# A change to a kernel

A Trainium2 kernel in raw Bass. Each change is traced through the code before it is run; then its result is given, and at the end why.

## The inputs

The reference program's inputs, by name, type and shape:

~~~text
L0_attn_x: float32 [4, 1024, 128]
L0_attn_qkv_w: float32 [128, 16, 192]
L0_attn_qkv_b: float32 [16, 192]
L0_attn_out_w: float32 [16, 64, 128]
L0_attn_out_b: float32 [128]
L0_ffn_w_gate: int32 [384, 128]
L0_ffn_w_up: int32 [384, 128]
L0_ffn_w_down: int32 [128, 384]
L1_attn_ln_w: float32 [128]
L1_attn_ln_b: float32 [128]
L1_attn_w_slow: float32 [128, 3088]
L1_attn_w_out: float32 [1024, 128]
L1_ffn_Wg: float32 [128, 8]
L1_ffn_W1: float32 [8, 128, 256]
L1_ffn_b1: float32 [8, 256]
L1_ffn_W2: float32 [8, 256, 128]
L1_ffn_b2: float32 [8, 128]
~~~

## The kernel

This version passes the check below. Parts that the changes do not touch are left out, as marked.

~~~python
from contextlib import ExitStack
import concourse.bass as bass
from concourse import mybir
F32 = mybir.dt.float32
F32R = mybir.dt.float32r
BF16 = mybir.dt.bfloat16
I32 = mybir.dt.int32
ALU = mybir.AluOpType
ACT = mybir.ActivationFunctionType
AX = mybir.AxisListType
P = 128
E = 128
B, S = 4, 1024
ROWS = S // P
H, D = 16, 64
PAIRS = H // 2
HID = 384
NHID = HID // P
X, XH, NXB = 8, 256, 2
TOP = 2
QG = 2
GB = ROWS // QG
EPS = 1e-5
# ... lines 24 to 30 stand in the diff
def flips_before(qb):
    return qb if qb < GB else GB + 2 * (qb - GB)
def block_kernel(nc, x, qkv_w, qkv_b, out_w, out_b, w_gate, w_up, w_down, ln_w, ln_b, w_slow, w_out,
                 Wg, W1, b1, W2, b2, out):
    top = ExitStack()
    with top:
        def sem(name):
            return top.enter_context(nc.semaphore(name))
# ... lines 39 to 42 left out
        pair = [psum("pair0", [P, 1024]), psum("pair1", [P, 1024])]
# ... lines 44 to 48 left out
        columns = sbuf("columns", [P, COLUMNS])
        minus_half = sbuf("minus_half", [P, ROWS])
        eps = sbuf("eps", [P, ROWS])
        slow_sb = sbuf("slow_sb", [P, 3, H * D])
        beta_w = sbuf("beta_w", [P, H])
        wout_sb = sbuf("wout_sb", [P, PAIRS, E])
# ... lines 55 to 57 left out
        kept = pair, flip, accum, misc, x1, ident, columns, minus_half, eps
        late = slow_sb, beta_w, wout_sb, wg_sb, b2_sb, late_loaded
        layer0(nc, sem, sbuf, kept, x, qkv_w, qkv_b, out_w, out_b, w_gate, w_up, w_down, ln_w, ln_b,
               w_slow, w_out, Wg, b1, b2, late)
        layer1(nc, sem, sbuf, kept, W1, W2, late, out)
# ... lines 63 to 69 stand in the diff
            return sbuf(name, shape, dt, ctx)
        ident_bf = sb("ident_bf", [P, P], BF16)
        mask = sb("mask", [P, P], BF16)
        stage = sb("stage", [COLUMNS, P])
        outb_bc = sb("outb_bc", [P, E])
        bv_bc = sb("bv_bc", [P, H * D])
        outw_sb = sb("outw_sb", [P, PAIRS, E])
# ... lines 77 to 79 left out
        xn_all = sb("xn_all", [P, B, ROWS, E])
        xn = sb("xn", [P, ROWS, E])
        xnT = sb("xnT", [P, S])
# ... lines 83 to 93 stand in the diff
        recip = sb("recip", [P, 2 * GB])
        recip_x = sb("recip_x", [P, 2 * GB, D])
        recip_T = sb("recip_T", [P, 512])
        probs = sb("probs", [P, 2, 2, S])
        probs_T = sb("probs_T", [P, 2, ROWS, 512])
        att_T = sb("att_T", [P, PAIRS, S])
        act_gate = sb("act_gate", [P, S])
        hid_T = sb("hid_T", [P, NHID, S])
        raw = att_T[:, 0:2, :].rearrange("p a b -> p (a b)").bitcast(I32)[:, 0:3 * HID] \
# ... lines 103 to 109 stand in the diff
        x_loaded, pair_loaded, q_scaled = sem("x_loaded"), sem("pair_loaded"), sem("q_scaled")
        ident_made, mask_made, const_step = sem("ident_made"), sem("mask_made"), sem("const_step")
        ints_scaled, setup_flipped, setup_copied = sem("ints_scaled"), sem("setup_flipped"), sem("setup_copied")
        bq_scaled, dve_step = sem("bq_scaled"), sem("dve_step")
        var_ready, rstd_ready, pool_step = sem("var_ready"), sem("rstd_ready"), sem("pool_step")
# ... lines 115 to 121 stand in the diff
        flip0_kept, flip1_kept = sem("flip0_kept"), sem("flip1_kept")
        recip_step, recip_ready = sem("recip_step"), sem("recip_ready")
        recip_flipped, recipT_kept = sem("recip_flipped"), sem("recipT_kept")
        pv_ready, att_kept = sem("pv_ready"), sem("att_kept")
        gate_ready, up_ready, silu_ready, hid_kept = sem("gate_ready"), sem("up_ready"), sem("silu_ready"), sem("hid_kept")
# ... lines 127 to 133 stand in the diff
            half = 512 * (qb % 2) if qb < GB else 0
            return slice(half, half + P * (qb + 1))
        with nc.Block() as block:
            @block.sync
            def _(sp):
                with sp.Fori(0, B) as b:
                    sp.dma_start(x1[:, bass.ds(b, 1), :, :].rearrange("p a r e -> p (a r) e"), x_v[b]).then_inc(x_loaded, 16)
                for w, src in enumerate((w_gate, w_up)):
                    sp.dma_start(raw[:, w, :].rearrange("p (j e) -> p j e", j=NHID),
# ... lines 143 to 151 stand in the diff
                sp.dma_start(bv_bc[:].rearrange("p (h d) -> p h d", h=H),
                             qkv_b[:, 2 * D:3 * D].unsqueeze(0).broadcast_to([P, H, D])).then_inc(small_loaded, 16)
                with sp.Fori(0, B) as b:
# ... lines 155 to 162 stand in the diff
                pool.memset(ident[:], 0.0).then_inc(const_step, 1)
                pool.wait_ge(const_step, 1)
                pool.affine_select(out=ident[:], in_=ident[:], compare_op=ALU.not_equal, fill=1.0, base=0,
                                   pattern=[[-1, P]], channel_multiplier=1).then_inc(ident_made, 1)
                pool.memset(minus_half[:], -0.5).then_inc(const_step, 1)
                pool.memset(mask[:], 0.0).then_inc(const_step, 1)
                pool.wait_ge(const_step, 3)
                pool.affine_select(out=mask[:], in_=mask[:], compare_op=ALU.is_ge, fill=MASKED, base=0,
                                   pattern=[[-1, P]], channel_multiplier=1).then_inc(mask_made, 1)
                pool.wait_ge(ident_made, 1)
                pool.tensor_copy(ident_bf[:], ident[:]).then_inc(mask_made, 1)
                for b in range(B):
                    pool.wait_ge(var_ready, b + 1)
                    pool.tensor_tensor(rstd[:, b, :], mv[:, b, :, 1], eps[:], ALU.add).then_inc(pool_step, 1)
                    pool.wait_ge(pool_step, b + 1)
                    pool.tensor_tensor(rstd[:, b, :], rstd[:, b, :], minus_half[:], ALU.pow).then_inc(rstd_ready, 1)
                with pool.Fori(0, B) as b:
                    pool.wait_ge(xn_ready, b + 1)
                    pool.wait_ge(xn_flipped1, b + CREDIT)
                    pool.wait_ge(consts_made, 2)
# ... lines 183 to 191 stand in the diff
                                       x1[:, bass.ds(b, 1), :, :].rearrange("p a r e -> p (a r) e"),
                                       outb_bc[:].unsqueeze(1).broadcast_to([P, ROWS, E]), ALU.add).then_inc(xob_ready, 1)
            @block.scalar
            def _(act):
# ... lines 196 to 207 stand in the diff
                    act.activation(probs[:, h, qb % 2, 0:P * (qb + 1)], pair[h][:, columns_of(qb)], ACT.Exp,
                                   bias=neg_max[:, i:i + 1], accum_out=row_sum[:, i:i + 1]).then_inc(probs_ready, 1)
                def keep_flip(it, qb, h):
                    g, key0 = group(qb)
                    lo = 0 if g == 0 else GB
                    act.wait_ge(flipped1, it * FLIPS + flips_before(qb) + (h if g else 0) + 1)
                    at = P * (qb % GB)
                    act.activation(probs_T[:, h, key0 + lo:key0 + qb + 1, at:at + P],
                                   flip[1][:, 0:P * (qb + 1 - lo)].rearrange("p (k q) -> p k q", q=P),
                                   ACT.Copy).then_inc(flip1_kept, 1)
                def keep_recip(it, g):
                    act.wait_ge(recip_flipped, it * QG + g + 1 + CREDIT)
                    act.wait_ge(att_kept, it * QG + g + CREDIT)
                    act.activation(recip_T[:], misc[:], ACT.Copy).then_inc(recipT_kept, 1)
                def begin(it):
                    for qb in range(2):
                        for h in range(2):
                            softmax(it, qb, h)
                def unit(it, n, more):
                    for qb in range(2):
                        keep_flip(it, qb, 1)
# ... lines 229 to 251 stand in the diff
                act.wait_ge(ints_loaded, 48)
                act.dma_start(outw_sb[:], out_w.rearrange("(n h) d e -> (h d) n e", h=2)).then_inc(outw_loaded, 16)
                slow_v = w_slow.rearrange("e (h f) -> e h f", h=H)
                for c in range(3):
                    act.dma_start(slow_sb[:, c, :].rearrange("p (h d) -> p h d", h=H),
                                  slow_v[:, :, c * D:(c + 1) * D]).then_inc(late_loaded, 16)
                act.dma_start(beta_w[:].unsqueeze(2), slow_v[:, :, 3 * D:3 * D + 1],
                              allow_slow_non_contiguous=True).then_inc(late_loaded, 16)
                act.dma_start(wout_sb[:], w_out.rearrange("(n p) e -> p n e", p=P)).then_inc(late_loaded, 16)
                act.dma_start(wg_sb[:], Wg).then_inc(late_loaded, 16)
                act.dma_start(b2_sb[:], b2).then_inc(late_loaded, 16)
# ... lines 263 to 271 stand in the diff
                        act.activation(act_gate[:], pair[0][:], ACT.Silu).then_inc(silu_ready, 1)
                    begin(b * PAIRS)
                    with act.Fori(0, PAIRS - 1) as n:
                        unit(b * PAIRS + n, n, True)
                    unit(b * PAIRS + PAIRS - 1, PAIRS - 1, False)
            @block.vector
            def _(dve):
                dve.sem_inc(flip0_kept, CREDIT)
                dve.sem_inc(att_kept, CREDIT)
                dve.sem_inc(hid_kept, CREDIT)
                dve.sem_inc(x1_kept, CREDIT)
                dve.memset(zero[:], 0.0).then_inc(consts_made, 1)
                dve.memset(scale_row[:], SCALE).then_inc(consts_made, 1)
# ... lines 285 to 298 left out
                with dve.Fori(0, B) as b:
                    dve.wait_ge(rstd_ready, b + 1)
                    for r in range(ROWS):
                        last = dve.tensor_scalar(xn_all[:, bass.ds(b, 1), r, :].rearrange("p a e -> p (a e)"),
                                                 x1[:, bass.ds(b, 1), r, :].rearrange("p a e -> p (a e)"),
                                                 mv[:, bass.ds(b, 1), r, 0:1].rearrange("p a e -> p (a e)"),
                                                 rstd[:, bass.ds(b, 1), r:r + 1].rearrange("p a e -> p (a e)"),
                                                 ALU.subtract, ALU.mult)
                    last.then_inc(xn_ready, 1)
                dve.wait_ge(setup_flipped, 1)
                dve.tensor_copy(gate_T[:], pair[0][:, 0:HID]).then_inc(setup_copied, 1)
                dve.tensor_copy(up_T[:], pair[0][:, HID:2 * HID]).then_inc(setup_copied, 1)
                dve.tensor_copy(down_T[:], pair[1][:, 0:HID]).then_inc(setup_copied, 1)
                dve.tensor_copy(columns[:], pair[1][:, 512:512 + COLUMNS]).then_inc(setup_copied, 1)
                dve.wait_ge(setup_copied, 4)
# ... lines 314 to 326 stand in the diff
                    dve.tensor_reduce(out=neg_max[:, i:i + 1], in_=pair[h][:, columns_of(qb)], axis=AX.X,
                                      op=ALU.max, negate=True).then_inc(max_ready, 1)
                def keep_flip(it, qb, h):
                    g, key0 = group(qb)
                    hi = qb + 1 if g == 0 else GB
                    dve.wait_ge(flipped0, it * FLIPS + flips_before(qb) + (h if g else 0) + 1)
                    at = P * (qb % GB)
                    dve.tensor_copy(probs_T[:, h, key0:key0 + hi, at:at + P],
                                    flip[0][:, 0:P * hi].rearrange("p (k q) -> p k q", q=P)).then_inc(flip0_kept, 1)
                def invert(it, g):
                    dve.wait_ge(probs_ready, it * SCORES + 2 * GB * (g + 1) + CREDIT)
                    dve.wait_ge(recip_flipped, it * QG + g + CREDIT)
                    dve.reciprocal(recip[:], row_sum[:, 2 * GB * g:2 * GB * (g + 1)]).then_inc(recip_step, 1)
                    dve.wait_ge(recip_step, it * QG + g + 1)
                    dve.tensor_copy(recip_x[:], recip[:].unsqueeze(2).broadcast_to([P, 2 * GB, D])).then_inc(recip_ready, 1)
                def normalise(it, n, g):
                    dve.wait_ge(recipT_kept, it * QG + g + 1 + CREDIT)
                    dve.wait_ge(pv_ready, it * QG + g + 1)
                    dve.tensor_tensor(att_T[:, bass.ds(n, 1), 512 * g:512 * (g + 1)].rearrange("p a q -> p (a q)"),
                                      accum[:], recip_T[:], ALU.mult).then_inc(att_kept, 1)
                def first_maxima(it):
                    for qb in range(2):
                        for h in range(2):
                            maximum(it, qb, h)
                def keep_values(it, n, half):
                    if half == 0:
                        dve.wait_ge(low_weighed, it + CREDIT)
                    dve.wait_ge(v_made, 2 * it + half + 1 + CREDIT)
                    dve.tensor_tensor(v_sb[:, GB * half:GB * (half + 1), :],
                                      (flip[0], misc)[half][:].rearrange("p (r d) -> p r d", r=GB),
                                      bv_bc[:, bass.ds(n * 2 * D, 2 * D)].unsqueeze(1).broadcast_to([P, GB, 2 * D]),
                                      ALU.add).then_inc(v_kept, 1)
                def unit(it, n, more):
                    for qb in range(2):
                        keep_flip(it, qb, 0)
# ... lines 362 to 388 stand in the diff
                    if more:
                        keep_values(it + 1, n + 1, 1)
                def add_branches(b, f):
                    dve.wait_ge(xob_ready, b + 1)
                    dve.wait_ge(branch_ready, 2 * b + f + 1)
                    rows = x1[:, bass.ds(b, 1), GB * f:GB * (f + 1), :].rearrange("p a r e -> p (a r e)")
                    dve.tensor_tensor(rows, flip[f][:], rows, ALU.add).then_inc(x1_kept, 1)
                def batch(b, first):
                    dve.wait_ge(xn_flipped0, b + 1)
# ... lines 398 to 406 stand in the diff
                        dve.wait_ge(silu_ready, b * NHID + j + 1)
                        dve.wait_ge(up_ready, b * NHID + j + 1)
                        dve.tensor_tensor(hid_T[:, j, :], pair[1][:], act_gate[:], ALU.mult).then_inc(hid_kept, 1)
                        if j:
                            keep_values(b * PAIRS, 0, j - 1)
                    first_maxima(b * PAIRS)
                    with dve.Fori(0, PAIRS - 1) as n:
                        unit(b * PAIRS + n, n, True)
                    unit(b * PAIRS + PAIRS - 1, PAIRS - 1, False)
# ... lines 416 to 421 left out
            def _(pe):
                pe.sem_inc(v_made, CREDIT)
                pe.sem_inc(low_weighed, CREDIT)
                pe.sem_inc(xn_flipped1, CREDIT)
                pe.sem_inc(recip_flipped, CREDIT)
                pe.wait_ge(ident_made, 1)
                pe.wait_ge(ints_scaled, 1)
                pe.wait_ge(stage_loaded, 16 * 7)
                for w in range(2):
                    for j in range(NHID):
                        pe.transpose(pair[0][:, w * HID + j * P:w * HID + (j + 1) * P], raw_f[:, w, j * P:(j + 1) * P], ident[:])
                for j in range(NHID):
                    pe.transpose(pair[1][:, j * P:(j + 1) * P], raw_f[:, 2, j * P:(j + 1) * P], ident[:])
# ... lines 435 to 446 stand in the diff
                    if half:
                        pe.wait_ge(recipT_kept, it * QG + CREDIT)
                    for r in range(GB):
                        last = pe.matmul((flip[0], misc)[half][:, P * r:P * (r + 1)],
# ... lines 451 to 472 stand in the diff
                    todo = [(h, at0, 0, qb + 1)] if qb < GB else [(0, at0 + h, 0, GB), (1, at0 + h, GB, qb + 1)]
                    for f, before, lo, hi in todo:
                        pe.wait_ge((flip0_kept, flip1_kept)[f], before)
                        for k in range(lo, hi):
                            last = pe.transpose(flip[f][:, P * (k - lo):P * (k - lo + 1)],
                                                probs[:, h, qb % 2, P * k:P * (k + 1)], ident[:])
                        last.then_inc((flipped0, flipped1)[f], 1)
                def flip_recip(it, g):
# ... lines 481 to 483 left out
                    else:
                        pe.wait_ge(recipT_kept, it * QG + 1 + CREDIT)
                    for qb in range(GB):
# ... lines 487 to 489 left out
                def weigh(it, g, lo, hi):
                    keys, key0 = GB * (g + 1), group(g * GB)[1]
                    if lo == 0:
                        done = it * FLIPS + flips_before(GB * (g + 1)) + CREDIT
                        pe.wait_ge(flip0_kept, done)
                        pe.wait_ge(flip1_kept, done)
                        pe.wait_ge(att_kept, it * QG + g + CREDIT)
                    for k in range(lo, hi):
                        at = P * max(0, k - GB * g)
                        for h in range(2):
                            last = pe.matmul(accum[D * h:D * (h + 1), at:512], lhsT=v_sb[:, k, D * h:D * (h + 1)],
                                             rhs=probs_T[:, h, key0 + k, at:512], start=k == 0, stop=k == keys - 1)
                    if hi == keys:
                        last.then_inc(pv_ready, 1)
                    elif g:
# ... lines 505 to 543 stand in the diff
                        first_scores(it + 1)
                        project_values(it + 1, 0)
                    weigh(it, 1, GB, 2 * GB)
                    if more:
                        project_values(it + 1, 1)
                def sum_branches(b, lo, hi):
                    for r in range(lo, hi):
                        dst = flip[r // GB][:, P * (r % GB):P * (r % GB + 1)]
                        for n in range(PAIRS):
                            pe.matmul(dst, lhsT=att_T[:, n, P * r:P * (r + 1)], rhs=outw_sb[:, n, :], start=n == 0, stop=False)
                        for j in range(NHID):
                            last = pe.matmul(dst, lhsT=hid_T[:, j, P * r:P * (r + 1)], rhs=down_T[:, P * j:P * (j + 1)],
                                             start=False, stop=j == NHID - 1)
                        if r % GB == GB - 1:
                            last.then_inc(branch_ready, 1)
                def batch(b, first):
                    pe.wait_ge(xn_placed, b + 1)
                    if not first:
                        pe.wait_ge(probs_ready, b * PAIRS * SCORES + CREDIT)
                    for r in range(ROWS):
                        last = pe.transpose(pair[0][:, P * r:P * (r + 1)], xn[:, r, :], ident[:])
                        if r == GB - 1:
                            last.then_inc(xn_flipped0, 1)
                    last.then_inc(xn_flipped1, 1)
                    if not first:
                        pe.wait_ge(outw_loaded, 16)
                        pe.wait_ge(att_kept, b * PAIRS * QG + CREDIT)
                        sum_branches(b - 1, 0, GB)
# ... lines 572 to 589 stand in the diff
                                pe.wait_ge(hid_kept, b * NHID + j + CREDIT)
                            for half in range(2):
                                last = pe.matmul(pair[h][:, 512 * half:512 * (half + 1)], lhsT=w_T[:, P * j:P * (j + 1)],
                                                 rhs=xnT[:, 512 * half:512 * (half + 1)], start=True, stop=True)
                            last.then_inc((gate_ready, up_ready)[h], 1)
                        if j:
                            if j == 1:
                                pe.wait_ge(x1_kept, 2 * b + CREDIT)
                            project_values(b * PAIRS, j - 1)
                    pe.wait_ge(silu_ready, (b + 1) * NHID)
                    pe.wait_ge(hid_kept, (b + 1) * NHID + CREDIT)
                    first_scores(b * PAIRS)
                    with pe.Fori(0, PAIRS - 1) as n:
                        unit(b * PAIRS + n, True)
                    unit(b * PAIRS + PAIRS - 1, False)
# ... lines 605 to 607 left out
                pe.wait_ge(att_kept, B * PAIRS * QG + CREDIT)
                sum_branches(B - 1, 0, ROWS)
# ... lines 610 to 616 stand in the diff
    PRODS = 2 * B - 1
    SUMS = B - 1
# ... lines 619 to 622 left out
    with ctx:
        def sb(name, shape, dt=F32):
            return sbuf(name, shape, dt, ctx)
        w1_sb = sb("w1_sb", [P, X, XH])
        w2_sb = sb("w2_sb", [P, X, NXB, E])
# ... lines 628 to 644 left out
        score = sb("score", [P, B, X])
# ... lines 646 to 661 left out
        outs_T = sb("outs_T", [P, PAIRS, P])
        hid = sb("hid", [P, 2, NXB, B * P])
# ... lines 664 to 684 left out
        def rows_of(t):
            return x1[:, :, bass.ds(t, 1), :].rearrange("p s a e -> p s (a e)")
        def row_of(t, s):
            return x1[:, s, bass.ds(t, 1), :].rearrange("p a e -> p (a e)")
# ... lines 689 to 693 left out
        with nc.Block() as block:
            @block.sync
            def _(sp):
                sp.dma_start(w1_sb[:], W1.rearrange("x e h -> e x h")).then_inc(experts_loaded, 16)
                sp.dma_start(w2_sb[:], W2.rearrange("x (j p) e -> p x j e", p=P)).then_inc(experts_loaded, 16)
                with sp.Fori(0, ROWS) as t:
                    sp.wait_ge(fin_ready, t + 1)
                    sp.dma_start(out_v[t], rows_of(t)).then_inc(stored, 16)
                sp.wait_ge(stored, 16 * ROWS)
            @block.gpsimd
            def _(pool):
# ... lines 705 to 708 left out
                def deviation(t, mv, rstd, ready, step, done):
                    pool.wait_ge(ready, t + 1)
                    pool.tensor_tensor(rstd[:], mv[:, :, 1], eps[:, 0:B], ALU.add).then_inc(varn_step, 1)
# ... lines 712 to 717 left out
                def residual(t):
                    pool.wait_ge(nrm_ready, t + 1)
                    pool.wait_ge(earlier_made, 1)
                    pool.tensor_tensor(rows_of(t), nrm[:], rows_of(t), ALU.add).then_inc(resid_ready, 1)
# ... lines 722 to 731 left out
                def row2(t):
# ... lines 733 to 736 left out
                    pool.tensor_tensor(terms[0][:].rearrange("p s (h d) -> p (s h) d", h=H),
                                       vs[:, 0:B - 1, :].rearrange("p s (h d) -> p (s h) d", h=H),
                                       M_2[:].rearrange("p s h -> p (s h)").unsqueeze(2).broadcast_to([P, (B - 1) * H, D]),
                                       ALU.mult).then_inc(row2_ready, 1)
                def sums(t, r):
# ... lines 742 to 745 left out
                    rows = terms[r % 2]
                    for k in range(1, r + 1):
                        if k > 1:
                            pool.wait_ge(sum_step, STEPS * t + (r - 1) * (r - 2) // 2 + k - 1)
                        pool.tensor_tensor(rows[:, 0, :], rows[:, 0, :], rows[:, k, :], ALU.add
# ... lines 751 to 776 left out
            def _(act):
                def begin(t):
# ... lines 779 to 781 left out
                    act.activation(h_T[:], flip[1][:], ACT.Identity, bias=lnb_col, scale=lnw_col).then_inc(hT_kept, 1)
# ... lines 783 to 792 left out
                def exps(t, s, first):
                    for k in range(2):
# ... lines 795 to 797 left out
                        act.activation(e_buf[:, k, :], pair[(3 * s + k) % 2][:], ACT.Relu, scale=-1.0).then_inc(low_ready, 1)
                        act.wait_ge(low_ready, 2 * (B * t + s) + k + 1)
                        act.activation(e_buf[:, k, :], e_buf[:, k, :], ACT.Exp, scale=-1.0).then_inc(e_ready, 1)
                def keep_values(t, s, first):
# ... lines 802 to 805 left out
                    act.activation(vs[:, s, :] if s else v_next[:], pair[(3 * s + 2) % 2][:], ACT.Copy).then_inc(vs_kept, 1)
# ... lines 807 to 809 left out
                def relus(t, e, first):
                    for j in range(NXB):
                        act.wait_ge(hid_ready, X * NXB * t + NXB * e + j + 1)
                        if e >= 2 or not first:
                            act.wait_ge(y_ready, X * t + e - 1)
                        act.activation(hid[:, e % 2, j, :], flip[j][:], ACT.Relu,
                                       bias=b1_col[:, NXB * e + j:NXB * e + j + 1]).then_inc(hid_kept, 1)
                def keep_out(t, r):
                    for j in range(2):
                        act.wait_ge(out_flipped, HALVES * t + 2 * r + j + 1)
                        act.activation(outs_T[:, PAIRS // 2 * j:PAIRS // 2 * (j + 1), :].rearrange("p n q -> p (n q)"),
# ... lines 821 to 826 left out
                def tile(t, first, last):
                    for s in range(B):
# ... lines 829 to 836 left out
                        elif not first:
# ... lines 838 to 855 left out
            def _(dve):
# ... lines 857 to 875 left out
                def normalise(src, dst, mv, rstd, rstd_ready, done, t):
                    dve.wait_ge(rstd_ready, t + 1)
                    for s in range(B):
                        last = dve.tensor_scalar(dst[:, s, :], src(s), mv[:, s, 0:1], rstd[:, s:s + 1],
                                                 ALU.subtract, ALU.mult)
# ... lines 881 to 892 left out
                def logits(t):
# ... lines 894 to 898 left out
                    dve.tensor_tensor(gate[:], z, over(mx), ALU.subtract).then_inc(logit_ready, 1)
                    dve.wait_ge(beta_exp, t + 1)
                    link(dve.tensor_scalar(sig[:, 1, :], sig[:, 1, :], 1.0, None, ALU.add))
                    link(dve.reciprocal(sig[:, 1, :], sig[:, 1, :]))
                    link(dve.tensor_tensor(beta[:].rearrange("p s h -> p (s h)"), sig[:, 0, :], sig[:, 1, :], ALU.mult))
                def gates(t):
# ... lines 905 to 907 left out
                    link(dve.tensor_reduce(out=total, in_=gate[:], axis=AX.X, op=ALU.add))
# ... lines 909 to 916 left out
                    link(dve.tensor_tensor(above[:], above[:], equal[:], ALU.add))
                    link(dve.tensor_reduce(out=rank[:], in_=above[:], axis=AX.X, op=ALU.add))
                    link(dve.scalar_tensor_tensor(rank[:], rank[:], float(TOP), gate[:], ALU.is_lt, ALU.mult))
                    link(dve.tensor_reduce(out=top_sum, in_=rank[:], axis=AX.X, op=ALU.add))
                    link(dve.reciprocal(inv, top_sum))
                    dve.tensor_tensor(score[:], rank[:], over(inv), ALU.mult).then_inc(score_ready, 1)
                    dve.wait_ge(score_ready, t + 1)
                def keep(t, s, first):
                    for k, dst in enumerate((qs[:, s % 2, :], ks[:, s, :])):
# ... lines 926 to 928 left out
                        dve.scalar_tensor_tensor(dst, pair[(3 * s + k) % 2][:], 0.0, e_buf[:, k, :],
                                                 ALU.max, ALU.add).then_inc(qk_kept, 1)
                def invert(t, s):
                    base = 3 * (B * t + s)
                    dve.wait_ge(qk_kept, 2 * (B * t + s + 1))
                    dve.tensor_reduce(out=inv_qk[:, s, 0, :], in_=heads(qs[:, s % 2, :]), axis=AX.X, op=ALU.add)
                    dve.tensor_reduce(out=inv_qk[:, s, 1, :], in_=heads(ks[:, s, :]), axis=AX.X, op=ALU.add).then_inc(inv_step, 1)
                    dve.wait_ge(inv_step, base + 1)
                    dve.reciprocal(inv_qk[:, s, :, :], inv_qk[:, s, :, :]).then_inc(inv_step, 1)
                    dve.wait_ge(inv_step, base + 2)
                    dve.tensor_tensor(U[:, s, s, :], inv_qk[:, s, 1, :], beta[:, s, :], ALU.mult).then_inc(inv_step, 1)
                    dve.wait_ge(inv_step, base + 3)
                    dve.scalar_tensor_tensor(decay[:, s, :], inv_qk[:, s, 1, :], -1.0, U[:, s, s, :], ALU.mult, ALU.mult)
# ... lines 942 to 949 left out
                def sum_products(t, r):
# ... lines 951 to 955 left out
                    dve.tensor_reduce(out=qk[:, 0:r + 1, :], in_=src[:, r:2 * r + 1, :].rearrange("p s (h d) -> p s h d", h=H),
                                      axis=AX.X, op=ALU.add).then_inc(prod_used, 1)
# ... lines 958 to 1043 left out
            def _(pe):
# ... lines 1045 to 1067 left out
                def project(t, s, c, first):
                    n = 3 * s + c
                    if c == 2:
                        pe.wait_ge(qk_kept, 2 * (B * t + s) + 1)
                    elif c == 1 and (s or not first):
                        pe.wait_ge(vs_kept, B * t + s)
                    elif c == 0 and (s or not first):
                        pe.wait_ge(qk_kept, 2 * (B * t + s))
                    for half in range(2):
                        last = pe.matmul(pair[n % 2][:, 512 * half:512 * (half + 1)], lhsT=h_T[:, P * s:P * (s + 1)],
                                         rhs=slow_sb[:, c, 512 * half:512 * (half + 1)], start=True, stop=True)
                    last.then_inc(part_ready, 1)
                def hidden(t, e, first):
                    for j in range(NXB):
# ... lines 1082 to 1085 left out
                        else:
                            pe.wait_ge(hid_kept, X * NXB * t + NXB * (e - 1) + j + 1)
                        pe.matmul(flip[j][:], lhsT=w1_sb[:, e, P * j:P * (j + 1)], rhs=nrm_T[:], start=True,
                                  stop=True).then_inc(hid_ready, 1)
                def expert(t, e, first):
                    pe.wait_ge(hid_kept, X * NXB * t + NXB * (e + 1))
# ... lines 1092 to 1098 left out
                def flip_scores(t):
                    pe.wait_ge(score_ready, t + 1)
                    pe.wait_ge(hid_kept, NXB * (X * t + 3 * XS + 1))
# ... lines 1102 to 1104 left out
                def flip_out(t, r, now, slot):
# ... lines 1106 to 1109 left out
                    for j in range(2):
# ... lines 1111 to 1114 left out
                        else:
                            pe.wait_ge(hid_kept, X * NXB * now + NXB * min(XS * (slot + 1), X - 1) + j + 1)
                        for n in range(PAIRS // 2):
                            at = P * (PAIRS // 2 * j + n)
# ... lines 1119 to 1189 left out
~~~

## The check

Each version is built for the chip and then run in the instruction-level simulator with its race detector on. The run must end, and the outputs must be finite and agree with the reference within bounds. A version can fail by a data race, a semaphore race, a deadlock, NaN or inf, wrong values, a read of memory that it has not written, or a refusal by the build. The simulator fills memory that was never written with NaN and refuses most reads of bytes that still belong to an earlier tile.

## Change 1, to the kernel above

~~~diff
--- before.py
+++ after.py
@@ -24,7 +24,7 @@
 SCALE = D ** -0.5
 INT_SCALE = 1.0 / 127.0
 MASKED = -0.7 * 3.4028234663852886e38
-COLUMNS = 2 * H + X * NXB + 2
+COLUMNS = 2 * PAIRS + X * NXB + 2
 CREDIT = 1
 SCORES = 2 * ROWS
 FLIPS = GB + 2 * GB
@@ -63,7 +63,7 @@
 def layer0(nc, sem, sbuf, kept, x, qkv_w, qkv_b, out_w, out_b, w_gate, w_up, w_down, ln_w, ln_b, w_slow, w_out, Wg, b1, b2, late):
     pair, flip, accum, misc, x1, ident, columns, minus_half, eps = kept
     slow_sb, beta_w, wout_sb, wg_sb, b2_sb, late_loaded = late
-    bq8, bk = columns[:, 0:H], columns[:, H:2 * H]
+    bq8, bk = columns[:, 0:PAIRS], columns[:, PAIRS:2 * PAIRS]
     ctx = ExitStack()
     with ctx:
         def sb(name, shape, dt=F32):
@@ -83,11 +83,9 @@
         stats = sb("stats", [P, ROWS, 6])
         mv = sb("mv", [P, B, ROWS, 2])
         rstd = sb("rstd", [P, B, ROWS])
-        w_qk = sb("w_qk", [P, 2, 2, 2, D])
+        w_qk = sb("w_qk", [P, 2, 2, D])
         w_v = sb("w_v", [P, 2, D])
-        q_st = [sb(f"q_st{h}", [P, S], F32R) for h in range(2)]
-        k_hi = [sb(f"k_hi{h}", [P, S], F32R) for h in range(2)]
-        k_lo = [sb(f"k_lo{h}", [P, S], F32R) for h in range(2)]
+        q_sb, k_sb = sb("q_sb", [P, S]), sb("k_sb", [P, S])
         v_sb = sb("v_sb", [P, ROWS, 2 * D])
         neg_max = sb("neg_max", [P, SCORES])
         row_sum = sb("row_sum", [P, SCORES])
@@ -103,7 +101,7 @@
             .rearrange("p (w n) -> p w n", w=3)
         raw_f = hid_T[:, 0:2, :].rearrange("p a b -> p (a b)")[:, 0:3 * HID].rearrange("p (w n) -> p w n", w=3)
         zero = sb("zero", [P, E])
-        scale_row = sb("scale_row", [P, 4 * D])
+        scale_row = sb("scale_row", [P, 2 * D])
         consts_made = sem("consts_made")
         ints_loaded, small_loaded = sem("ints_loaded"), sem("small_loaded")
         stage_loaded, outw_loaded = sem("stage_loaded"), sem("outw_loaded")
@@ -115,7 +113,7 @@
         xn_ready, xob_ready, xn_placed = sem("xn_ready"), sem("xob_ready"), sem("xn_placed")
         xn_flipped0, xn_flipped1 = sem("xn_flipped0"), sem("xn_flipped1")
         xnT_dve, xnT_act = sem("xnT_dve"), sem("xnT_act")
-        proj_made, hi_kept, lo_kept = sem("proj_made"), sem("hi_kept"), sem("lo_kept")
+        proj_made, q_kept, k_kept = sem("proj_made"), sem("q_kept"), sem("k_kept")
         v_made, v_kept, low_weighed = sem("v_made"), sem("v_kept"), sem("low_weighed")
         scores_ready, max_ready, probs_ready = sem("scores_ready"), sem("max_ready"), sem("probs_ready")
         flipped0, flipped1 = sem("flipped0"), sem("flipped1")
@@ -127,7 +125,7 @@
         branch_ready, x1_kept = sem("branch_ready"), sem("x1_kept")
         x_v = x.rearrange("b (r p) e -> b p r e", p=P)
         qkv_v = qkv_w.rearrange("e (n h) (c d) -> n e c h d", h=2, c=3)
-        qkvb_v = qkv_b.rearrange("h (c d) -> c h d", c=3)
+        qkvb_v = qkv_b.rearrange("(n h) (c d) -> c n h d", h=2, c=3)
         def group(qb):
             return qb // GB, (GB if qb < GB else 0)
         def columns_of(qb):
@@ -143,9 +141,9 @@
                                  src.rearrange("(j p) e -> p j e", p=P)).then_inc(ints_loaded, 16)
                 sp.dma_start(raw[:, 2, :], w_down).then_inc(ints_loaded, 16)
                 for c in range(2):
-                    for copy in range(2):
-                        sp.dma_start(stage[c * H:(c + 1) * H, copy * D:(copy + 1) * D], qkvb_v[c]).then_inc(stage_loaded, 16)
-                sp.dma_start(stage[2 * H:2 * H + X * NXB, :], b1.rearrange("x (j p) -> (x j) p", p=P)).then_inc(stage_loaded, 16)
+                    sp.dma_start(stage[c * PAIRS:(c + 1) * PAIRS, :].rearrange("n (h d) -> n h d", h=2),
+                                 qkvb_v[c]).then_inc(stage_loaded, 16)
+                sp.dma_start(stage[2 * PAIRS:2 * PAIRS + X * NXB, :], b1.rearrange("x (j p) -> (x j) p", p=P)).then_inc(stage_loaded, 16)
                 sp.dma_start(stage[COLUMNS - 2:COLUMNS - 1, :], ln_w.unsqueeze(0)).then_inc(stage_loaded, 16)
                 sp.dma_start(stage[COLUMNS - 1:COLUMNS, :], ln_b.unsqueeze(0)).then_inc(stage_loaded, 16)
                 sp.dma_start(outb_bc[:], out_b.unsqueeze(0).broadcast_to([P, E])).then_inc(small_loaded, 16)
@@ -155,8 +153,7 @@
                     with sp.Fori(0, PAIRS) as n:
                         sp.wait_ge(v_made, 2 * (b * PAIRS + n) + CREDIT)
                         for c in range(2):
-                            for copy in range(2):
-                                sp.dma_start(w_qk[:, c, :, copy, :], qkv_v[n, :, c]).then_inc(pair_loaded, 16)
+                            sp.dma_start(w_qk[:, c, :, :], qkv_v[n, :, c]).then_inc(pair_loaded, 16)
                         sp.dma_start(w_v[:], qkv_v[n, :, 2]).then_inc(pair_loaded, 16)
             @block.gpsimd
             def _(pool):
@@ -183,9 +180,9 @@
                     pool.tensor_tensor(xn[:], xn_all[:, bass.ds(b, 1), :, :].rearrange("p a r e -> p (a r) e"),
                                        zero[:].unsqueeze(1).broadcast_to([P, ROWS, E]), ALU.add).then_inc(xn_placed, 1)
                     with pool.Fori(0, PAIRS) as n:
-                        pool.wait_ge(pair_loaded, 80 * (b * PAIRS + n + 1))
-                        pool.tensor_tensor(w_qk[:, 0, :, :, :].rearrange("p h c d -> p (h c d)"),
-                                           w_qk[:, 0, :, :, :].rearrange("p h c d -> p (h c d)"),
+                        pool.wait_ge(pair_loaded, 48 * (b * PAIRS + n + 1))
+                        pool.tensor_tensor(w_qk[:, 0, :, :].rearrange("p h d -> p (h d)"),
+                                           w_qk[:, 0, :, :].rearrange("p h d -> p (h d)"),
                                            scale_row[:], ALU.mult).then_inc(q_scaled, 1)
                     pool.wait_ge(small_loaded, 32)
                     pool.tensor_tensor(x1[:, bass.ds(b, 1), :, :].rearrange("p a r e -> p (a r) e"),
@@ -196,12 +193,10 @@
                 act.sem_inc(probs_ready, CREDIT)
                 act.sem_inc(flip1_kept, CREDIT)
                 act.sem_inc(recipT_kept, CREDIT)
-                def keep_part(it, n, h, c):
-                    act.wait_ge(proj_made, 4 * it + 2 * c + h + 1)
+                def keep_queries(it, n):
+                    act.wait_ge(proj_made, 2 * it + 1)
                     act.wait_ge(bq_scaled, 1)
-                    bias = (bq8, bk)[c]
-                    act.activation((q_st, k_hi)[c][h][:], pair[h][:], ACT.Identity, bias=bias[:, bass.ds(2 * n + h, 1)]
-                                   ).then_inc(hi_kept, 1)
+                    act.activation(q_sb[:], pair[0][:], ACT.Identity, bias=bq8[:, bass.ds(n, 1)]).then_inc(q_kept, 1)
                 def softmax(it, qb, h):
                     i = 2 * qb + h
                     act.wait_ge(max_ready, it * SCORES + i + 1)
@@ -229,23 +224,23 @@
                         for h in range(2):
                             softmax(it, qb + 2, h)
                     keep_flip(it, 2, 1)
-                    softmax(it, 4, 0)
+                    for h in range(2):
+                        softmax(it, 4, h)
                     keep_flip(it, 3, 1)
-                    softmax(it, 4, 1)
-                    softmax(it, 5, 0)
+                    for h in range(2):
+                        softmax(it, 5, h)
                     keep_recip(it, 0)
-                    keep_flip(it, 4, 0)
-                    softmax(it, 5, 1)
                     for qb in range(4, ROWS - 2):
                         for h in range(2):
-                            if (qb, h) != (4, 0):
-                                keep_flip(it, qb, h)
+                            keep_flip(it, qb, h)
+                        for h in range(2):
                             softmax(it, qb + 2, h)
-                    for qb in range(ROWS - 2, ROWS):
-                        for h in range(2):
-                            keep_flip(it, qb, h)
-                            if more:
-                                keep_part(it + 1, n + 1, h, qb - (ROWS - 2))
+                    for h in range(2):
+                        keep_flip(it, ROWS - 2, h)
+                    if more:
+                        keep_queries(it + 1, n + 1)
+                    for h in range(2):
+                        keep_flip(it, ROWS - 1, h)
                     keep_recip(it, 1)
                     if more:
                         begin(it + 1)
@@ -263,9 +258,7 @@
                 with act.Fori(0, B) as b:
                     act.wait_ge(xn_flipped1, b + 1 + CREDIT)
                     act.activation(xnT[:, 512:1024], pair[0][:, 512:1024], ACT.Copy).then_inc(xnT_act, 1)
-                    for c in range(2):
-                        for h in range(2):
-                            keep_part(b * PAIRS, 0, h, c)
+                    keep_queries(b * PAIRS, 0)
                     for j in range(NHID):
                         act.wait_ge(gate_ready, b * NHID + j + 1)
                         act.wait_ge(hid_kept, b * NHID + j + CREDIT)
@@ -314,13 +307,9 @@
                 dve.tensor_scalar(bq8, bq8, SCALE, None, ALU.mult).then_inc(bq_scaled, 1)
                 dve.wait_ge(bq_scaled, 1)
                 dve.wait_ge(small_loaded, 32)
-                def keep_rest(it, n, h, c):
-                    dve.wait_ge(hi_kept, 4 * it + 2 * c + h + 1)
-                    rows = slice(D, P) if c == 0 else slice(0, P)
-                    bias = (bq8, bk)[c]
-                    dve.scalar_tensor_tensor((q_st, k_lo)[c][h][rows, :], pair[h][rows, :], bias[rows, bass.ds(2 * n + h, 1)],
-                                             (q_st, k_hi)[c][h][rows, :].bitcast(F32), ALU.add, ALU.subtract
-                                             ).then_inc(lo_kept, 1)
+                def keep_keys(it, n):
+                    dve.wait_ge(proj_made, 2 * it + 2)
+                    dve.tensor_scalar(k_sb[:], pair[1][:], bk[:, bass.ds(n, 1)], None, ALU.add).then_inc(k_kept, 1)
                 def maximum(it, qb, h):
                     i = 2 * qb + h
                     dve.wait_ge(scores_ready, it * SCORES + i + 1)
@@ -362,27 +351,26 @@
                         for h in range(2):
                             maximum(it, qb + 2, h)
                     keep_flip(it, 2, 0)
-                    maximum(it, 4, 0)
+                    for h in range(2):
+                        maximum(it, 4, h)
                     keep_flip(it, 3, 0)
-                    maximum(it, 4, 1)
-                    invert(it, 0)
                     for h in range(2):
                         maximum(it, 5, h)
+                    invert(it, 0)
                     for qb in range(4, ROWS - 2):
                         for h in range(2):
                             keep_flip(it, qb, h)
+                        for h in range(2):
                             maximum(it, qb + 2, h)
                     for h in range(2):
                         keep_flip(it, ROWS - 2, h)
                     normalise(it, n, 0)
                     for h in range(2):
-                        if more:
-                            keep_rest(it + 1, n + 1, h, 0)
                         keep_flip(it, ROWS - 1, h)
+                    if more:
+                        keep_keys(it + 1, n + 1)
                     invert(it, 1)
                     if more:
-                        for h in range(2):
-                            keep_rest(it + 1, n + 1, h, 1)
                         first_maxima(it + 1)
                         keep_values(it + 1, n + 1, 0)
                     normalise(it, n, 1)
@@ -398,9 +386,7 @@
                     dve.tensor_copy(xnT[:, 0:512], pair[0][:, 0:512]).then_inc(xnT_dve, 1)
                     if not first:
                         add_branches(b - 1, 0)
-                    for c in range(2):
-                        for h in range(2):
-                            keep_rest(b * PAIRS, 0, h, c)
+                    keep_keys(b * PAIRS, 0)
                     if not first:
                         add_branches(b - 1, 1)
                     for j in range(NHID):
@@ -435,12 +421,10 @@
                 pe.transpose(pair[1][:, 512:512 + COLUMNS], stage[:], ident[0:COLUMNS, 0:COLUMNS]).then_inc(setup_flipped, 1)
                 pe.wait_ge(mask_made, 2)
                 pe.wait_ge(setup_copied, 4)
-                def project(it, h, c):
-                    if c:
-                        pe.wait_ge(lo_kept, 4 * it + h + 1)
+                def project(it, c):
                     for half in range(2):
-                        last = pe.matmul(pair[h][:, 512 * half:512 * (half + 1)],
-                                         lhsT=w_qk[:, c, h, :, :].rearrange("p c d -> p (c d)"),
+                        last = pe.matmul(pair[c][:, 512 * half:512 * (half + 1)],
+                                         lhsT=w_qk[:, c, :, :].rearrange("p h d -> p (h d)"),
                                          rhs=xnT[:, 512 * half:512 * (half + 1)], start=True, stop=True)
                     last.then_inc(proj_made, 1)
                 def project_values(it, half):
@@ -451,22 +435,22 @@
                                          lhsT=xnT[:, P * (GB * half + r):P * (GB * half + r + 1)],
                                          rhs=w_v[:].rearrange("p h d -> p (h d)"), start=True, stop=True)
                     last.then_inc(v_made, 1)
-                def score(it, qb, h):
+                def score(it, qb):
                     if qb < 2:
-                        pe.wait_ge(lo_kept, 4 * it + 2 + h + 1)
-                    elif qb < GB:
-                        pe.wait_ge(probs_ready, it * SCORES + 2 * (qb - 2) + h + 1 + CREDIT)
+                        pe.wait_ge(q_kept, it + 1)
+                        pe.wait_ge(k_kept, it + 1)
                     else:
-                        pe.wait_ge(probs_ready, it * SCORES + 2 * (qb - 1) + h + 1 + CREDIT)
+                        pe.wait_ge(probs_ready, it * SCORES + 2 * (qb - (2 if qb < GB else 1)) + 2 + CREDIT)
                     L = P * (qb + 1)
                     at = columns_of(qb).start
                     for lo in range(0, L, 512):
-                        w = max(2 * P, min(512, L - lo))
-                        for k, part in enumerate((k_hi, k_lo)):
-                            pe.matmul(pair[h][:, at + lo:at + lo + w], lhsT=q_st[h][:, P * qb:P * (qb + 1)],
-                                      rhs=part[h][:, lo:lo + w], start=k == 0, stop=k == 1 and lo + 512 < L)
-                    pe.matmul(pair[h][:, at + L - P:at + L], lhsT=ident_bf[:], rhs=mask[:], start=False, stop=True
-                              ).then_inc(scores_ready, 1)
+                        w = min(512, L - lo)
+                        for h in range(2):
+                            pe.matmul(pair[h][:, at + lo:at + lo + w], lhsT=q_sb[D * h:D * (h + 1), P * qb:P * (qb + 1)],
+                                      rhs=k_sb[D * h:D * (h + 1), lo:lo + w], start=True, stop=lo + 512 < L)
+                    for h in range(2):
+                        pe.matmul(pair[h][:, at + L - P:at + L], lhsT=ident_bf[:], rhs=mask[:], start=False, stop=True
+                                  ).then_inc(scores_ready, 1)
                 def flip_probs(it, qb, h):
                     pe.wait_ge(probs_ready, it * SCORES + 2 * qb + h + 1 + CREDIT)
                     at0 = it * FLIPS + flips_before(qb) + CREDIT
@@ -505,39 +489,36 @@
                         last.then_inc(low_weighed, 1)
                 def first_scores(it):
                     for qb in range(2):
-                        for h in range(2):
-                            score(it, qb, h)
+                        score(it, qb)
                 def unit(it, more):
                     pe.wait_ge(v_kept, 2 * it + 1)
                     for qb in range(2):
                         for h in range(2):
                             flip_probs(it, qb, h)
-                        for h in range(2):
-                            score(it, qb + 2, h)
+                        score(it, qb + 2)
                     for h in range(2):
                         flip_probs(it, 2, h)
+                    score(it, 4)
                     for h in range(2):
-                        score(it, 4, h)
                         flip_probs(it, 3, h)
-                    score(it, 5, 0)
                     weigh(it, 0, 0, GB)
-                    score(it, 5, 1)
+                    score(it, 5)
                     flip_recip(it, 0)
                     for qb in range(4, ROWS - 2):
                         for h in range(2):
                             flip_probs(it, qb, h)
-                            score(it, qb + 2, h)
+                        score(it, qb + 2)
+                    for h in range(2):
+                        flip_probs(it, ROWS - 2, h)
                     if more:
                         pe.wait_ge(q_scaled, it + 2)
-                    for h in range(2):
-                        flip_probs(it, ROWS - 2, h)
-                        if more:
-                            pe.wait_ge(probs_ready, it * SCORES + 2 * (ROWS - 1) + h + 1 + CREDIT)
-                            project(it + 1, h, 0)
-                    for h in range(2):
-                        flip_probs(it, ROWS - 1, h)
-                        if more:
-                            project(it + 1, h, 1)
+                        pe.wait_ge(probs_ready, it * SCORES + 2 * (ROWS - 1) + 1 + CREDIT)
+                        project(it + 1, 0)
+                    flip_probs(it, ROWS - 1, 0)
+                    if more:
+                        pe.wait_ge(probs_ready, it * SCORES + 2 * (ROWS - 1) + 2 + CREDIT)
+                        project(it + 1, 1)
+                    flip_probs(it, ROWS - 1, 1)
                     weigh(it, 1, 0, GB)
                     flip_recip(it, 1)
                     if more:
@@ -572,18 +553,14 @@
                     pe.wait_ge(xnT_dve, b + 1)
                     pe.wait_ge(xnT_act, b + 1)
                     pe.wait_ge(q_scaled, b * PAIRS + 1)
-                    for h in range(2):
-                        project(b * PAIRS, h, 0)
+                    project(b * PAIRS, 0)
+                    project(b * PAIRS, 1)
                     if not first:
-                        sum_branches(b - 1, GB, ROWS - 2)
-                    for h in range(2):
-                        project(b * PAIRS, h, 1)
-                        if not first:
-                            sum_branches(b - 1, ROWS - 2 + h, ROWS - 1 + h)
+                        sum_branches(b - 1, GB, ROWS)
                     for j in range(NHID):
                         for h, w_T in enumerate((gate_T, up_T)):
                             if j == 0:
-                                pe.wait_ge(lo_kept, 4 * PAIRS * b + 2 + h + 1)
+                                pe.wait_ge((q_kept, k_kept)[h], PAIRS * b + 1)
                             elif h == 0:
                                 pe.wait_ge(silu_ready, b * NHID + j)
                             else:
@@ -610,7 +587,7 @@
 def layer1(nc, sem, sbuf, kept, W1, W2, late, out):
     pair, flip, accum, misc, x1, ident, columns, minus_half, eps = kept
     slow_sb, beta_w, wout_sb, wg_sb, b2_sb, late_loaded = late
-    b1_col, lnw_col, lnb_col = columns[:, 2 * H:2 * H + X * NXB], columns[:, COLUMNS - 2:COLUMNS - 1], columns[:, COLUMNS - 1:COLUMNS]
+    b1_col, lnw_col, lnb_col = columns[:, 2 * PAIRS:2 * PAIRS + X * NXB], columns[:, COLUMNS - 2:COLUMNS - 1], columns[:, COLUMNS - 1:COLUMNS]
     HD = H * D
     PARTS = 3 * B
     XS = X // B
~~~

### Trace

1. The hunks in order.
- `COLUMNS` goes from 2·16+16+2 = 50 to 2·8+16+2 = 34. `bq8` and `bk` become columns 0:8 and 8:16.
- `w_qk` loses its copy axis. `q_st`, `k_hi` and `k_lo` (six [P, 1024] tiles) give way to `q_sb` and `k_sb`. `scale_row` shrinks to 128 columns.
- Semaphores `hi_kept` and `lo_kept` become `q_kept` and `k_kept`. `qkvb_v` gets a pair axis.
- SP queue: the bias loads into `stage` drop from four to two, and the b1 rows move. The `w_qk` loads drop from four to two per pair.
- Pool: the `pair_loaded` wait goes from 80 to 48, and the scaling shape changes.
- ACT: `keep_part` becomes `keep_queries`, and the unit is reordered.
- DVE: `keep_rest` becomes `keep_keys`, and the unit is reordered.
- PE: `project`, `score`, the unit order, `batch` and the j == 0 wait change.
- Layer 1: the `b1_col` offsets change.

2. Layout of `stage`. Bias rows are c·8:(c+1)·8, so 0:8 and 8:16. b1 takes 16:32, ln_w row 32 and ln_b row 33, so all 34 rows are written. Row n holds head 2n in columns 0:64 and head 2n+1 in 64:128. The transpose writes `pair[1][:, 512:546]`, inside the bank that starts at 512, with `ident[0:34, 0:34]` matching 34 input partitions. `columns` copies the same 34 columns. In layer 1, `b1_col` is 16:32 and the norm columns are 32 and 33. The layout closes.

3. Count of `stage_loaded`. Before the change, `for c in range(2)` with `for copy in range(2)` gave 4 DMAs, and b1, ln_w and ln_b gave 3 more, so 7 × 16 = 112. After it, one DMA per c gives 2, plus the same 3, so 5 × 16 = 80. Which waits read this semaphore? PE has `pe.wait_ge(stage_loaded, 16 * 7)` just before the weight transposes. That line is not inside any hunk: the PE hunk opens later, at the transpose of `stage[:]`. The wait therefore remains 112.

4. Could another increment supply the missing 32? `outb_bc` and `bv_bc` increment `small_loaded`, the raw weights increment `ints_loaded`, and `outw_sb` increments `outw_loaded`. The late ACT loads increment `late_loaded`. The old total was exactly 7 × 16 with the printed DMAs alone, which is the constant in the wait. The DMA loop over c is a Python loop run once, outside any `Fori`. The Trainium skill states that each DMA's full semaphore increment is 16 whatever its shape ("DMA: Bandwidth & Descriptors"), so the split of a [8, 2, 64] transfer adds nothing. The value stops at 80 and PE stays at this wait.

5. What hangs on PE there? `setup_flipped` is incremented only by the last setup transpose, behind the wait. DVE stops at `dve.wait_ge(setup_flipped, 1)`. ACT reaches `act.wait_ge(xn_flipped1, b + 1 + CREDIT)`, needing 2 at b = 0, while PE's credit gives 1. SP at b = 0, n = 0 passes `v_made` ≥ 1 through the credit, issues three loads, then needs 3 at n = 1. Pool scales the first pair and then needs `pair_loaded` ≥ 96 with 48 present. None of them can feed `stage_loaded`, since SP's five increments were issued before its batch loop. The block cannot end.

6. Does anything fail before that point? The first pair load is two `w_qk` DMAs and one `w_v` DMA, 3 × 16 = 48, and Pool waits for 48 · 1. The scaling covers `w_qk[:, 0]` as [P, 128] against `scale_row` [P, 128], written under `consts_made` ≥ 2. No order inside the three loads is needed, because the full total is waited for. The next overwrite of `w_qk` waits for `v_made` 3, so no early race is found.

7. Is each new operand legal? `project` uses fp32 `lhsT` [P, 128] and `rhs` [P, 512] into one 2 KiB bank. In `score`, both operands for h = 1 start at partition 64 and the output spans 128 partitions from 0. Row tile 64 with K = 64 fits the allowed start partitions of 0/32/64/96. The width is at most 512 and the regions start at 0 or 512, so no bank is crossed: qb = 1 writes 512:768, and qb = 7 writes 0:512 and 512:1024. The h = 0 and h = 1 outputs lie in `pair[0]` and `pair[1]`, so different row tiles do not write the same bank. `keep_keys` has one PSUM tensor and a [P, 1] scalar from SBUF. No refusal follows. Space falls.

8. Accumulation flags. For L ≤ 512 the score matmul has `start=True, stop=False`, then the mask matmul has `start=False, stop=True`. For qb = 4, the first chunk has stop = True (0 + 512 < 640) and the second chunk, of width 128, has stop = False; the mask at 512:640 closes it. Each bank has one start per block, so no first-matmul flag clears another open group.

9. Waits on `pair` in the steady unit, had the setup completed. `score(it, 2)` waits for 2·0 + 2 + 1 = 3, both heads of block 0, and writes columns 0:384, the half block 0 used. `score(it, 4)` waits for 2·3 + 3 = 9, all of blocks 0 to 3, and writes 0:640. `score(it, 5)` waits for 2·4 + 3 = 11. ACT issues both block 4 softmaxes before `keep_flip(it, 3, 1)`, and DVE issues both block 4 maxima before its flip 3, so the softmaxes and maxima of PE's block 4 scores do not depend on its later flips. `project(it + 1, 0)` waits for softmax (7, 0) and `project(it + 1, 1)` for (7, 1), covering each `pair` tile. These close.

10. Reuse of `q_sb` and `k_sb`. ACT writes `q_sb` for it + 1 after `proj_made` 2(it+1)+1. That increment is on a PE matmul issued after the last scores, and the skill's "TensorE: Matmul & The Clock Gate" says matmuls complete in program order. The same covers `k_sb` at 2(it+1)+2. At j == 0 the gate matmuls wait for `q_kept` and the up matmuls for `k_kept`, each at 8b + 1, matching one increment per pair. No second fault shows here.

11. Weighing. The rewritten attention path closes, but it is reached only after PE passes its setup wait. The first fault met is the stale 112 against a reachable 80; it holds on every schedule and stops every engine of layer 0. No race or wrong value can come before it from the lines traced. The forecast is a hang at `pe.wait_ge(stage_loaded, 16 * 7)`.

Verdict before the run: it deadlocks (chance of passing: 2 in 100).

### Result

The version deadlocked.

~~~text
DeadlockException: Deadlock detected!
simulate(): machine quiescent with 32 timeline(s) still parked — deadlock:
  core 0 I-1512: parked on SemWait { wait: SyncWait { sync_type: semaphore, id: 104, ant_name: Some("stage_loaded"), wait_mode: sem_ge_imm, wait_value: Some(112), wait_reg: None }, receive_overhead_ns: 29 }
  core 0 I-180: parked on SemWait { wait: SyncWait { sync_type: semaphore, id: 107, ant_name: Some("pair_loaded"), wait_mode: sem_ge_reg, wait_value: None, wait_reg: Some("Pool_tmp_177") }, receive_overhead_ns: 35 }
  core 0 I-211: parked on SemWait { wait: SyncWait { sync_type: semaphore, id: 124, ant_name: Some("xn_flipped1"), wait_mode: sem_ge_reg, wait_value: None, wait_reg: Some("Activation_tmp_208") }, receive_overhead_ns: 8 }
[cut]
~~~

## Trying a fix

Steps 3 and 4 found this fault: `I-1512` is parked on `stage_loaded` with `wait_value: Some(112)`, while five loads bring it to 80. The repair must make the wait ask for the five loads that remain, 16 * 5.

~~~diff
--- before.py
+++ after.py
@@ -413,5 +413,5 @@
                 pe.wait_ge(ident_made, 1)
                 pe.wait_ge(ints_scaled, 1)
-                pe.wait_ge(stage_loaded, 16 * 7)
+                pe.wait_ge(stage_loaded, 16 * 5)
                 for w in range(2):
                     for j in range(NHID):
~~~

With 80 both asked for and reached, PE passes once every row of `stage` has landed, and the setup transposes release DVE, ACT and the later pair loads. The risk is a second fault behind the hang: the new waits on `q_kept`, `k_kept` and `probs_ready`, the accuracy of plain fp32 scores, or left-out lines that still use the old layout. The traced counts close, so a pass is likely. Chance of passing: 77 in 100.

The patched version passed the check.

The run confirms that a wait for 80 is met and that the rest of change 1 passes in the simulator; the patched version was not run on a chip. The patch cures the fault: 80 is the full total of the five loads, so each row of `stage` still lands before its transpose. It adds no order, gives up no part of the change, and no other printed wait reads `stage_loaded`.

## Why change 1 failed

The deciding rule is that a wait above the total of all increments never ends. The totals come from the code; the Trainium skill's page "DMA: Bandwidth & Descriptors" adds that a DMA has completed at its full increment of 16. Before the change, the loop `for copy in range(2)` supplied the two loads that made the total equal the wait. A chip would hang too (not run).

The trace in hindsight. The forecast was right. Steps 3 and 4 decided it, and step 5 also named the Pool and ACT waits that the message prints; the register values are not printed, so its counts for them come from the code. Step 7 closed the bank question for the two heads' score matmuls but did not set the full-height mask matmul beside them. The pass of the patched version settles, for the simulator only, the doubts of steps 6 to 10 on early races, operand legality, accumulation flags and the reuse of `pair`, `q_sb` and `k_sb`. No second fault showed.

To carry over. When a change merges or removes DMAs that increment a semaphore, recount all its increments and compare the total with every wait on it, including waits that stand outside the changed lines.
